# A change to a kernel

A Trainium2 kernel in Tile. Each change is traced through the code before it is run; then its result is given, and at the end why.

## The reference

~~~python
import numpy as np
import jax
import jax.numpy as jnp
def _softmax(x, axis=-1):
    return jax.nn.softmax(x, axis=axis)
def _gelu(x):
    return jax.nn.gelu(x, approximate=True)
def _silu(x):
    return jax.nn.silu(x)
def _sigmoid(x):
    return jax.nn.sigmoid(x)
def _layernorm(x, axis=-1, eps=1e-5):
    m = jnp.mean(x, axis=axis, keepdims=True)
    v = jnp.var(x, axis=axis, keepdims=True)
    return (x - m) / jnp.sqrt(v + eps)
def _scatter_add(tgt, idx, src, axis=0):
    return tgt.at[idx].add(src)
def _segment_sum(src, seg, n):
    return jax.ops.segment_sum(src, seg, n)
kernel_name = 'mk_rec_standalone_d1_rec_0c4865'
def setup_inputs(seed: int = 0):
    np.random.seed(seed)
    _w = jnp.asarray
    def _rec_inputs():
        import jax
        import jax.numpy as jnp
        _rk = jax.random.key(seed)
        r_inputs = -0.000292821 + 1.00034 * jax.random.normal(jax.random.fold_in(_rk, 1), (4096, 32, 64), jnp.float32)
        return r_inputs
    r_inputs = _rec_inputs()
    def _L0_rec_setup():
        import jax, jax.numpy as jnp
        import numpy as np
        F = 32
        def _pair_indices(f):
            i_idx, j_idx = np.triu_indices(f, k=1)
            return (jnp.asarray(i_idx), jnp.asarray(j_idx))
        key = jax.random.key(seed)
        k1, k2 = jax.random.split(key)
        B, D = (2048, 64)
        P = F * (F - 1) // 2
        inputs = jax.random.normal(k1, (B, F, D), dtype=jnp.float32)
        W = jax.random.normal(k2, (P, D, D), dtype=jnp.float32) * (1.0 / np.sqrt(D))
        return {'inputs': inputs, 'W': W}
    _L0_rec_all = _L0_rec_setup()
    _L0_rec_in = {k: v for k, v in _L0_rec_all.items() if k in ('W', )}
    del _L0_rec_all
    return {
        "r_inputs": r_inputs,
        "L0_rec_W": _L0_rec_in["W"],
    }
def reference(r_inputs, L0_rec_W):
    import jax
    import jax.numpy as jnp
    def _L0_rec_ref(inputs, W):
        import jax, jax.numpy as jnp
        import numpy as np
        F = 32
        def _pair_indices(f):
            i_idx, j_idx = np.triu_indices(f, k=1)
            return (jnp.asarray(i_idx), jnp.asarray(j_idx))
        i_idx, j_idx = _pair_indices(F)
        vi = inputs[:, i_idx, :]
        vj = inputs[:, j_idx, :]
        vdotw = jnp.einsum('bpd,pde->bpe', vi, W)
        inter = vdotw * vj
        B = inputs.shape[0]
        return inter.reshape(B, -1)
    y = _L0_rec_ref(r_inputs, L0_rec_W)
    return y
~~~

## The kernel

This version passes the check below.

~~~python
from contextlib import ExitStack
import concourse.bass as bass
import concourse.tile as tile
from concourse import mybir
from concourse.bass import ts
from concourse.masks import make_identity
from concourse._compat import with_exitstack
F32 = mybir.dt.float32
F32R = mybir.dt.float32r
ALU = mybir.AluOpType
P = 128
NPS = 1024
BANK = 512
IG = 4
STORE = 2048
AHEAD = 2
STAGES = 3
@with_exitstack
def pair_bilinear_kernel(
    ctx: ExitStack,
    tc: tile.TileContext,
    x: bass.AP,
    w: bass.AP,
    out: bass.AP,
    F: int,
    D: int,
):
    nc = tc.nc
    B = x.shape[0]
    NT = B // P
    NG = F // IG
    width = [(F - 1 - i) * D for i in range(F)]
    off = [sum(width[:i]) for i in range(F + 1)]
    stores = []
    for i in range(F - 1):
        if stores and off[i + 1] - off[stores[-1][0]] <= STORE:
            stores[-1].append(i)
        else:
            stores.append([i])
    store_of = {i: s for s in stores for i in s}
    const = ctx.enter_context(tc.tile_pool(name="const", bufs=1))
    xpool = ctx.enter_context(tc.tile_pool(name="x", bufs=2))
    ppool = ctx.enter_context(tc.tile_pool(name="parts", bufs=2))
    spool = ctx.enter_context(tc.tile_pool(name="stat", bufs=3))
    opool = ctx.enter_context(tc.tile_pool(name="o", bufs=5))
    ps_t = ctx.enter_context(tc.tile_pool(name="ps_t", bufs=2, space=bass.MemoryType.PSUM))
    ps_m = ctx.enter_context(tc.tile_pool(name="ps_m", bufs=3, space=bass.MemoryType.PSUM))
    ident = const.tile([P, P], F32, tag="ident", name="ident")
    make_identity(nc, ident)
    wm = const.tile([P, off[F - 1]], F32R, tag="wm", name="wm")
    def load_x(t):
        xt = xpool.tile([P, F * D], F32, tag="x", name=f"x_{t}")
        nc.sync.dma_start(out=xt, in_=x[ts(t, P), :])
        return xt
    def stationary(t, g, xt):
        xg = xt[:, ts(g, IG * D)].rearrange("p (i d) -> p i d", d=D)
        parts = ppool.tile([P, IG, 3, D], F32R, tag="parts", name=f"parts_{t}_{g}")
        nc.scalar.copy(parts[:, :, 0, :], xg)
        nc.scalar.copy(parts[:, :, 2, :], parts[:, :, 0, :])
        nc.gpsimd.tensor_tensor(parts[:, :, 1, :], xg, parts[:, :, 0, :], ALU.subtract)
        flat = parts.bitcast(F32).rearrange("p i c d -> p i (c d)")
        st = spool.tile([P, 2, IG, P], F32R, tag="st", name=f"st_{t}_{g}")
        for s in range(2):
            pt = ps_t.tile([P, IG, P], F32, tag="pt", name=f"pt_{t}_{g}_{s}")
            for k in range(IG):
                nc.tensor.transpose(pt[:, k, :], flat[:, k, s * D : s * D + P], ident)
            nc.scalar.copy(st[:, s, :, :], pt)
        return st
    def load_w(q):
        sg = opool.tile([P, STORE], F32, tag="o", name=f"w_{q}")
        for h in range(2):
            i = 2 * q + h
            if width[i]:
                nc.sync.dma_start(
                    out=sg[h * D : (h + 1) * D, : width[i]],
                    in_=w[:, off[i] : off[i] + width[i]],
                )
        return sg
    def split_w(q, sg):
        for h in range(2):
            i = 2 * q + h
            if not width[i]:
                continue
            here, there = slice(h * D, (h + 1) * D), slice((1 - h) * D, (2 - h) * D)
            cols = slice(off[i], off[i] + width[i])
            src = sg[here, : width[i]]
            nc.scalar.copy(wm[here, cols], src)
            eng = nc.vector if h else nc.gpsimd
            eng.tensor_tensor(wm[there, cols], src, wm[here, cols], ALU.subtract)
    steps = [(t, g) for t in range(NT) for g in range(NG)]
    xs = {0: load_x(0)}
    sts, sgs = {}, {}
    for q in range(STAGES):
        sgs[q] = load_w(q)
    for k in range(AHEAD):
        t, g = steps[k]
        sts[k] = stationary(t, g, xs[t])
    osb = None
    for k, (t, g) in enumerate(steps):
        if g == 0 and t + 1 < NT:
            xs[t + 1] = load_x(t + 1)
        if k + AHEAD < len(steps):
            t1, g1 = steps[k + AHEAD]
            sts[k + AHEAD] = stationary(t1, g1, xs[t1])
        xt, st = xs[t], sts.pop(k)
        for i in range(g * IG, min((g + 1) * IG, F - 1)):
            if t == 0 and i % 2 == 0:
                split_w(i // 2, sgs.pop(i // 2))
                if i // 2 + STAGES < F // 2:
                    sgs[i // 2 + STAGES] = load_w(i // 2 + STAGES)
            group = store_of[i]
            o0 = off[group[0]]
            if i == group[0]:
                osb = opool.tile([P, STORE], F32, tag="o", name=f"o_{t}_{i}")
            for c0 in range(0, width[i], NPS):
                n = min(NPS, width[i] - c0)
                pm = ps_m.tile([P, NPS], F32, tag="pm", name=f"pm_{t}_{i}_{c0}")
                for s in range(2):
                    for b0 in range(0, n, BANK):
                        b1 = min(b0 + BANK, n)
                        nc.tensor.matmul(
                            pm[:, b0:b1],
                            st[:, s, i % IG, :],
                            wm[:, off[i] + c0 + b0 : off[i] + c0 + b1],
                            start=s == 0,
                            stop=s == 1,
                        )
                o = off[i] - o0 + c0
                xj = (i + 1) * D + c0
                nc.vector.tensor_tensor(
                    osb[:, o : o + n], pm[:, :n], xt[:, xj : xj + n], ALU.mult
                )
            if i == group[-1]:
                o1 = off[i + 1]
                nc.sync.dma_start(out=out[ts(t, P), o0:o1], in_=osb[:, : o1 - o0])
def kernel(r_inputs, L0_rec_W):
    import numpy as np
    import concourse.bacc as bacc
    from concourse.bass_utils import run_bass_kernel_spmd
    B, F, D = r_inputs.shape
    NP = L0_rec_W.shape[0]
    x = np.ascontiguousarray(r_inputs).reshape(B, F * D)
    w = np.ascontiguousarray(np.transpose(L0_rec_W, (1, 0, 2))).reshape(D, NP * D)
    nc = bacc.Bacc("TRN2", target_bir_lowering=False, num_devices=1)
    x_d = nc.dram_tensor("in_x_dram", x.shape, F32, kind="ExternalInput").ap()
    w_d = nc.dram_tensor("in_w_dram", w.shape, F32, kind="ExternalInput").ap()
    o_d = nc.dram_tensor("out_0_dram", (B, NP * D), F32, kind="ExternalOutput").ap()
    with tile.TileContext(nc) as tc:
        pair_bilinear_kernel(tc, x_d, w_d, o_d, F, D)
    r = run_bass_kernel_spmd(nc, [{"in_x_dram": x, "in_w_dram": w}], core_ids=[0])
    return r.results[0]["out_0_dram"]
~~~

## The check

Each version is built for the chip and then run in the instruction-level simulator with its race detector on. The run must end, and the outputs must be finite and agree with the reference within bounds. A version can fail by a data race, a semaphore race, a deadlock, NaN or inf, wrong values, a read of memory that it has not written, or a refusal by the build. The simulator fills memory that was never written with NaN and refuses most reads of bytes that still belong to an earlier tile. Tile gives a tile its slot at its first write; tiles of one tag take their slots in the order in which the code first writes them, while other ready work may be reordered; a deadlock over slots is found when the kernel is built. The race detector takes semaphore waits and drains, with what follows from them, as order. Queue order serves between TensorE's matmuls and transposes, except in the row-tile case below; on another engine it does not order a compute instruction's write after an earlier compute instruction's read, whatever the distance. It also counts as data races, when nothing orders them, two engines on one PSUM bank and 32-partition quadrant, reads included; two matmuls from different row tiles of one tiling mode into one bank and quadrant; and two Pool instructions in which different Q7 cores both read or both write the same 16 partitions, the cores being counted from each operand's start partition. A wait on an engine's compute instruction covers its earlier compute instructions. Most reads of SBUF or PSUM bytes last written under another tensor's name are refused, padding included.

## Change 1, to the kernel above

~~~diff
--- before.py
+++ after.py
@@ -11,9 +11,12 @@
 P = 128
 NPS = 1024
 BANK = 512
+LO_POOL = ()
 IG = 4
-STORE = 2048
-AHEAD = 2
+STORE = 1984
+LO_AHEAD = 1
+FIRST = 2
+XAHEAD = 6
 STAGES = 3
 @with_exitstack
 def pair_bilinear_kernel(
@@ -45,6 +48,7 @@
     opool = ctx.enter_context(tc.tile_pool(name="o", bufs=5))
     ps_t = ctx.enter_context(tc.tile_pool(name="ps_t", bufs=2, space=bass.MemoryType.PSUM))
     ps_m = ctx.enter_context(tc.tile_pool(name="ps_m", bufs=3, space=bass.MemoryType.PSUM))
+    ctx.enter_context(tc.manual_schedule())
     ident = const.tile([P, P], F32, tag="ident", name="ident")
     make_identity(nc, ident)
     wm = const.tile([P, off[F - 1]], F32R, tag="wm", name="wm")
@@ -52,12 +56,14 @@
         xt = xpool.tile([P, F * D], F32, tag="x", name=f"x_{t}")
         nc.sync.dma_start(out=xt, in_=x[ts(t, P), :])
         return xt
-    def stationary(t, g, xt):
-        xg = xt[:, ts(g, IG * D)].rearrange("p (i d) -> p i d", d=D)
+    def split_x(t, g):
+        xg = xs[t][:, ts(g, IG * D)].rearrange("p (i d) -> p i d", d=D)
         parts = ppool.tile([P, IG, 3, D], F32R, tag="parts", name=f"parts_{t}_{g}")
         nc.scalar.copy(parts[:, :, 0, :], xg)
+        nc.gpsimd.tensor_tensor(parts[:, :, 1, :], xg, parts[:, :, 0, :], ALU.subtract)
         nc.scalar.copy(parts[:, :, 2, :], parts[:, :, 0, :])
-        nc.gpsimd.tensor_tensor(parts[:, :, 1, :], xg, parts[:, :, 0, :], ALU.subtract)
+        return parts
+    def transpose_x(t, g, parts):
         flat = parts.bitcast(F32).rearrange("p i c d -> p i (c d)")
         st = spool.tile([P, 2, IG, P], F32R, tag="st", name=f"st_{t}_{g}")
         for s in range(2):
@@ -76,63 +82,85 @@
                     in_=w[:, off[i] : off[i] + width[i]],
                 )
         return sg
-    def split_w(q, sg):
-        for h in range(2):
-            i = 2 * q + h
-            if not width[i]:
-                continue
-            here, there = slice(h * D, (h + 1) * D), slice((1 - h) * D, (2 - h) * D)
-            cols = slice(off[i], off[i] + width[i])
-            src = sg[here, : width[i]]
-            nc.scalar.copy(wm[here, cols], src)
-            eng = nc.vector if h else nc.gpsimd
-            eng.tensor_tensor(wm[there, cols], src, wm[here, cols], ALU.subtract)
-    steps = [(t, g) for t in range(NT) for g in range(NG)]
-    xs = {0: load_x(0)}
-    sts, sgs = {}, {}
-    for q in range(STAGES):
-        sgs[q] = load_w(q)
-    for k in range(AHEAD):
-        t, g = steps[k]
-        sts[k] = stationary(t, g, xs[t])
-    osb = None
-    for k, (t, g) in enumerate(steps):
-        if g == 0 and t + 1 < NT:
-            xs[t + 1] = load_x(t + 1)
-        if k + AHEAD < len(steps):
-            t1, g1 = steps[k + AHEAD]
-            sts[k + AHEAD] = stationary(t1, g1, xs[t1])
-        xt, st = xs[t], sts.pop(k)
-        for i in range(g * IG, min((g + 1) * IG, F - 1)):
-            if t == 0 and i % 2 == 0:
-                split_w(i // 2, sgs.pop(i // 2))
-                if i // 2 + STAGES < F // 2:
-                    sgs[i // 2 + STAGES] = load_w(i // 2 + STAGES)
-            group = store_of[i]
-            o0 = off[group[0]]
-            if i == group[0]:
-                osb = opool.tile([P, STORE], F32, tag="o", name=f"o_{t}_{i}")
-            for c0 in range(0, width[i], NPS):
-                n = min(NPS, width[i] - c0)
-                pm = ps_m.tile([P, NPS], F32, tag="pm", name=f"pm_{t}_{i}_{c0}")
-                for s in range(2):
-                    for b0 in range(0, n, BANK):
-                        b1 = min(b0 + BANK, n)
-                        nc.tensor.matmul(
-                            pm[:, b0:b1],
-                            st[:, s, i % IG, :],
-                            wm[:, off[i] + c0 + b0 : off[i] + c0 + b1],
-                            start=s == 0,
-                            stop=s == 1,
-                        )
-                o = off[i] - o0 + c0
-                xj = (i + 1) * D + c0
-                nc.vector.tensor_tensor(
-                    osb[:, o : o + n], pm[:, :n], xt[:, xj : xj + n], ALU.mult
-                )
-            if i == group[-1]:
-                o1 = off[i + 1]
-                nc.sync.dma_start(out=out[ts(t, P), o0:o1], in_=osb[:, : o1 - o0])
+    def split_w(i):
+        h = i % 2
+        here, there = slice(h * D, (h + 1) * D), slice((1 - h) * D, (2 - h) * D)
+        cols = slice(off[i], off[i] + width[i])
+        src = sgs[i // 2][here, : width[i]]
+        nc.scalar.copy(wm[here, cols], src)
+        eng = nc.gpsimd if i in LO_POOL else nc.vector
+        eng.tensor_tensor(wm[there, cols], src, wm[here, cols], ALU.subtract)
+    def products(t, i, st, osb, o0):
+        for c0 in range(0, width[i], NPS):
+            n = min(NPS, width[i] - c0)
+            pm = ps_m.tile([P, NPS], F32, tag="pm", name=f"pm_{t}_{i}_{c0}")
+            for s in range(2):
+                for b0 in range(0, n, BANK):
+                    b1 = min(b0 + BANK, n)
+                    nc.tensor.matmul(
+                        pm[:, b0:b1],
+                        st[:, s, i % IG, :],
+                        wm[:, off[i] + c0 + b0 : off[i] + c0 + b1],
+                        start=s == 0,
+                        stop=s == 1,
+                    )
+            o = off[i] - o0 + c0
+            xj = (i + 1) * D + c0
+            nc.vector.tensor_tensor(
+                osb[:, o : o + n], pm[:, :n], xs[t][:, xj : xj + n], ALU.mult
+            )
+    NI = F - 1
+    units = [(t, g) for g in range(NG) for t in range(FIRST)]
+    units += [(t, g) for t in range(FIRST, NT) for g in range(NG)]
+    work = []
+    for g in range(NG):
+        for i in range(g * IG, min((g + 1) * IG, NI)):
+            work += [(t, i, g * FIRST + t) for t in range(FIRST)]
+    for k in range(NG * FIRST, len(units)):
+        t, g = units[k]
+        work += [(t, i, k) for i in range(g * IG, min((g + 1) * IG, NI))]
+    xs, parts, sts, sgs, osb = {}, {}, {}, {}, {}
+    def need_x(k):
+        if k < len(units) and units[k][0] not in xs:
+            xs[units[k][0]] = load_x(units[k][0])
+    def need_parts(k):
+        if k < len(units) and k not in parts:
+            parts[k] = split_x(*units[k])
+    def need_st(k):
+        if k < len(units) and k not in sts:
+            sts[k] = transpose_x(*units[k], parts[k])
+    def need_w(q):
+        if q < F // 2 and q not in sgs:
+            sgs[q] = load_w(q)
+    need_x(0)
+    need_w(0)
+    need_x(FIRST - 1)
+    for q in range(1, STAGES):
+        need_w(q)
+    split = -1
+    need_parts(0)
+    need_st(0)
+    last = -1
+    for t, i, k in work:
+        if t < FIRST:
+            while split < min(i + LO_AHEAD, NI - 1):
+                split += 1
+                split_w(split)
+                if split % 2:
+                    need_w(split // 2 + STAGES)
+        if k > last:
+            last = k
+            need_x(k + XAHEAD)
+            need_parts(k + 1)
+            need_st(k + 1)
+            need_parts(k + 2)
+        group = store_of[i]
+        o0, o1 = off[group[0]], off[group[-1] + 1]
+        if i == group[0]:
+            osb[t] = opool.tile([P, STORE], F32, tag="o", name=f"o_{t}_{i}")
+        products(t, i, sts[k], osb[t], o0)
+        if i == group[-1]:
+            nc.sync.dma_start(out=out[ts(t, P), o0:o1], in_=osb[t][:, : o1 - o0])
 def kernel(r_inputs, L0_rec_W):
     import numpy as np
     import concourse.bacc as bacc
~~~

### Trace

1. The hunks in order.
   - Constants: `LO_POOL = ()`, `STORE` 2048 → 1984 (tag "o" tile width and store grouping), `AHEAD` gives way to `LO_AHEAD = 1`, `FIRST = 2`, `XAHEAD = 6`.
   - `tc.manual_schedule()` is entered after the pools; the pools keep their bufs.
   - `split_x` and `transpose_x` replace `stationary` (tags "parts", "st", "pt"); the Pool subtract now precedes the second copy.
   - `split_w(i)` handles one row block; its subtract runs on Vector for every `i`.
   - `products` holds the matmuls and multiply (tag "pm", reads `xs[t]`).
   - The main loop becomes `units`, `work` and the `need_*` helpers; row tiles 0 and 1 are interleaved, and `osb` is keyed by `t`.

2. STORE = 1984: does every width fit? With F=32 and D=64, `width[0]` = 31*64 = 1984, exactly the tile. Groups are [0] to [14] singly (1088+1024 exceeds 1984 at 14), [15,16] = 1024+960 = 1984, [17,18] = 1728, [19,20] = 1472, [21,22,23] = 1728, [24..30] = 1792. None exceeds the tile, and the w pieces are at most 1984 wide. Tag "o" shrinks, so space does not grow.

3. `split_w`: are its operands legal? `src` and `wm[here, cols]` both start at partition h*64, so the two SBUF inputs share a quadrant; the output starts at the other half. The cap `min(i + LO_AHEAD, NI - 1)` stops at i=30, so the zero width at 31 is never sliced. For (0,0) the loop splits 0 and 1, and each later i splits i+1 ahead of its products. Both halves of `wm` are therefore written under its own name before the matmuls of that `i`.

4. `split_x`: does the new order break the parts? The Pool subtract reads slice 0, written by the preceding Scalar copy, and writes slice 1; the second copy writes slice 2. These are disjoint bytes with a tracked dependency on slice 0. `transpose_x` reads all three afterwards. The values are as before.

5. Tag "parts", 2 slots. The prologue makes parts 0 and st 0. At k=0: parts 1, st 1, parts 2; parts 0 has already been transposed. At k=1: st 2, then parts 3 after parts 1 has been read. At most two are live, so this closes.

6. Tag "st", 3 slots. Work for i=0..3 alternates k=0 and k=1. When k=1 begins, st 2 is made: 0, 1 and 2 are live. At (0,4,2) st 3 is wanted; st 0 and st 1 ended at i=3. At k=3, st 4 joins 2 and 3. Three slots suffice. PSUM: "pt" 2 banks, "pm" 3*2 = 6, total 8, unchanged.

7. Tag "o", 5 slots. Prologue: w_0, w_1, w_2. At (0,0): splits 0 and 1, then w_3, then o_0_0. w_0 is finished, so o_1_0 has a free slot. At i=1 only split 2 runs, so w_1, w_2 and w_3 stay live, and o_0_1 must take a slot whose store was issued, such as that of o_0_0. Is this circular? The store of o_0_0 precedes it on the sync queue. The steady count is three w and two o, so progress depends on stores actually leaving the sync queue.

8. Tag "x", 2 slots. `need_x(0)` loads x_0 and `need_x(FIRST - 1)` loads x_1. The main line is `need_x(k + XAHEAD)`. `units` holds 16 entries for tiles 0 and 1; `units[16]` = (2,0). The call first reaches 16 at k=10, unit (0,5), at work item (0,20,10). So x_2 is requested there. Are x_0 or x_1 finished? No: `products(0, i, ...)` reads `xs[0]` for i=20..30 after that line, and `need_parts` still splits units up to k=14 and k=15. Neither slot can be released until (0,30,14) or (1,30,15).

9. Can the sync queue go around the waiting load? The load is `nc.sync.dma_start(out=xt, ...)`. Under `manual_schedule`, whose name fixes the written order, it sits on sync before everything later there. The Trainium skill's DMA page says that DMA engines do not wait on semaphores and that any wait sits on the issuing sequencer before dispatch. A load waiting for a slot thus holds back the sync work behind it.

10. What sits behind it? At i=20, split 21 has just run and w_13 was requested before `need_x`. w_14 is requested after split 23, at i=22, and w_15 after split 25, both behind x_2. Split 28 reads w_14 and is needed by `products(0, 28, ...)`, which reads x_0. So x_2 waits for x_0 reads through i=30, these wait for `wm` columns of i=28, those wait for w_14, and w_14 waits behind x_2.

11. Is there a second link? At i=20, w_11, w_12, w_13, o_0_19 and o_1_19 fill the five "o" slots. The next tile, o_0_21, needs the store of o_0_19, issued after (0,20), again behind x_2. w_11 is not free until split 23 at i=22. So the cycle closes even sooner. Slot assignment in written order finds the same thing: no "x" slot has a release earlier than x_2's first write.

12. Later tiles: for t=2, k+6 reaches 24 at k=18, when x_1 is finished, so x_3 has a slot. The last trip, k=255, asks beyond `len(units)` and is guarded. Only the transition at k=10 fails.

13. Weighing: numbers, operand legality, parts, st and PSUM all close. The remaining fault is x_2 requested with both "x" slots in use and with w_14, w_15 and the stores behind it on sync. It follows from order on every run if the written order holds; only a scheduler free to move the load later would escape. The forecast is a deadlock over the "x" slots, probably found at build.

Verdict before the run: it deadlocks (chance of passing: 7 in 100).

### Result

The version deadlocked.

~~~text
DeadlockException: Deadlock detected!
Tile x_2_823 (needed by I-824, InstDMACopy from kernel.py::57) is waiting for a slot of tag 'x' of pool 'x' (bufs=2); all of that tag's slots are held by x_0_84, x_1_89.
Tile o_0_21_875 (needed by I-881, InstTensorTensor from kernel.py::109) is waiting for a slot of tag 'o' of pool 'o' (bufs=5); all of that tag's slots are held by o_0_19_804, o_1_19_811, w_11_716, w_12_785, w_13_820.
Tile pm_1_22_0_900 (needed by I-901, InstMatmult from kernel.py::100) is waiting for a slot of tag 'pm' of pool 'ps_m' (bufs=3); all of that tag's slots are held by pm_0_21_0_876, pm_0_22_0_894, pm_1_21_0_883.
If the tiles on a line above must be live at the same time, raise bufs= for their tag or give some of them another tag.
  line 176, in kernel: with tile.TileContext(nc) as tc:
~~~

## Why change 1 failed

Another version passed the same check. Against the failing version:

~~~diff
--- before.py
+++ after.py
@@ -42,7 +42,7 @@
             stores.append([i])
     store_of = {i: s for s in stores for i in s}
     const = ctx.enter_context(tc.tile_pool(name="const", bufs=1))
-    xpool = ctx.enter_context(tc.tile_pool(name="x", bufs=2))
+    xpool = ctx.enter_context(tc.tile_pool(name="x", bufs=3))
     ppool = ctx.enter_context(tc.tile_pool(name="parts", bufs=2))
     spool = ctx.enter_context(tc.tile_pool(name="stat", bufs=3))
     opool = ctx.enter_context(tc.tile_pool(name="o", bufs=5))
~~~

`need_x(k + XAHEAD)` asks for row tile 2 too early for a pool of `bufs=2`. With `FIRST = 2`, `units[16]` is (2, 0), so the call at k=10, work item (0, 20, 10), loads x_2.

Both slots are then held by x_0 and x_1. `products` reads them until i=30, at (0, 30, 14) and (1, 30, 15), and `split_x` reads them too. The load needs a release that lies later in the written order.

Behind it on the sync queue stands the store of group [19, 20] for tile 0, which would release o_0_19. Tag "o" is full with o_0_19, o_1_19, w_11, w_12 and w_13, so o_0_21 cannot start. w_11 is freed only by split 23, at i=22. The "pm" tiles of i=21 and 22 then fill their three slots, so pm_1_22 waits too. The message lists these three waits.

`xpool` with `bufs=3` gives x_2 a slot of its own at k=10, and the store goes out: a cure, since three row tiles really are live. The original kept `bufs=2` safely because it worked on one row tile at a time and loaded only the next. The deciding rule, that a tile gets its slot at its first write and waits while all slots of its tag are held, comes from the text of the check and the message.

On a chip. The build stops while the instructions are being ordered, so no program exists and nothing reaches a chip.

The trace in hindsight. Step 8 decided it, with k=10 and `units[16]`; step 11 named the five holders of tag "o" exactly as the message does. The recounts agree: the groups of step 2, the slots of steps 5 and 6, w_13 before x_2, w_14 at i=22, split 28 needing w_14, and k=18 for x_3.

Step 9 rested partly on a guess, that the name `manual_schedule` means written order; the waits in the message fit it. Step 13's doubt, a scheduler free to move the load later, is settled: the build stopped. The trace did not mention the wait on "pm", which follows from the stalled multiplies.

To carry over. When a change interleaves several row tiles and prefetches the next by a fixed step count, count at the prefetch's written position how many earlier tiles of that tag still have reads ahead, compare with `bufs`, and list what the same DMA queue must issue after the load.
